# Moving the next group's "dt" and "x4" stages to the end of the current group, between the two halves of the final layer norm

A Trainium2 kernel in raw Bass, reviewed for correctness before it was run.

## The reference

~~~python
import numpy as np
import jax
import jax.numpy as jnp
def _softmax(x, axis=-1):
    return jax.nn.softmax(x, axis=axis)
def _gelu(x):
    return jax.nn.gelu(x, approximate=True)
def _silu(x):
    return jax.nn.silu(x)
def _sigmoid(x):
    return jax.nn.sigmoid(x)
def _layernorm(x, axis=-1, eps=1e-05):
    m = jnp.mean(x, axis=axis, keepdims=True)
    v = jnp.var(x, axis=axis, keepdims=True)
    return (x - m) / jnp.sqrt(v + eps)
def _scatter_add(tgt, idx, src, axis=0):
    return tgt.at[idx].add(src)
def _segment_sum(src, seg, n):
    return jax.ops.segment_sum(src, seg, n)
kernel_name = 'mk_seq_postln_d1_jaxref_r8_f0b19b'
def setup_inputs(seed: int=0):
    np.random.seed(seed)
    _w = jnp.asarray
    def _L0_attn_setup():
        import jax, jax.numpy as jnp
        import numpy as np
        D_MODEL = 256
        EXPAND = 2
        D_INNER = EXPAND * D_MODEL
        D_SSM = D_INNER
        D_STATE = 128
        NGROUPS = 1
        HEADDIM = 64
        NHEADS = D_SSM // HEADDIM
        D_CONV = 4
        CHUNK = 32
        CONV_DIM = D_SSM + 2 * NGROUPS * D_STATE
        D_IN_PROJ = 2 * D_INNER + 2 * NGROUPS * D_STATE + NHEADS
        EPS = 1e-05
        def silu(x):
            return x * jax.nn.sigmoid(x)
        def softplus(x):
            return jnp.log1p(jnp.exp(-jnp.abs(x))) + jnp.maximum(x, 0)
        def segsum(x):
            T = x.shape[-1]
            xe = jnp.broadcast_to(x[..., :, None], x.shape + (T,))
            mask_lo = jnp.tril(jnp.ones((T, T), dtype=bool), k=-1)
            xe = jnp.where(mask_lo, xe, 0.0)
            s = jnp.cumsum(xe, axis=-2)
            mask = jnp.tril(jnp.ones((T, T), dtype=bool), k=0)
            return jnp.where(mask, s, -jnp.inf)
        def ssd(x, A, B, C, chunk_size):
            b, s, h, p = x.shape
            c = s // chunk_size
            resh = lambda m: m.reshape((b, c, chunk_size) + m.shape[2:])
            x, A, B, C = (resh(x), resh(A), resh(B), resh(C))
            A = jnp.transpose(A, (0, 3, 1, 2))
            A_cumsum = jnp.cumsum(A, axis=-1)
            L = jnp.exp(segsum(A))
            Y_diag = jnp.einsum('bclhn,bcshn,bhcls,bcshp->bclhp', C, B, L, x)
            decay_states = jnp.exp(A_cumsum[..., -1:] - A_cumsum)
            states = jnp.einsum('bclhn,bhcl,bclhp->bchpn', B, decay_states, x)
            init = jnp.zeros_like(states[:, :1])
            states = jnp.concatenate([init, states], axis=1)
            A_last = jnp.pad(A_cumsum[:, :, :, -1], ((0, 0), (0, 0), (1, 0)))
            decay_chunk = jnp.exp(segsum(A_last))
            new_states = jnp.einsum('bhzc,bchpn->bzhpn', decay_chunk, states)
            states, final_state = (new_states[:, :-1], new_states[:, -1])
            state_decay_out = jnp.exp(A_cumsum)
            Y_off = jnp.einsum('bclhn,bchpn,bhcl->bclhp', C, states, state_decay_out)
            Y = (Y_diag + Y_off).reshape(b, s, h, p)
            return (Y, final_state)
        key = jax.random.key(seed)
        ks = jax.random.split(key, 8)
        u = jax.random.normal(ks[0], (2, 512, D_MODEL), dtype=jnp.float32)
        W_in = jax.random.normal(ks[1], (D_MODEL, D_IN_PROJ), dtype=jnp.float32) * D_MODEL ** (-0.5)
        conv_w = jax.random.uniform(ks[2], (D_CONV, CONV_DIM), dtype=jnp.float32, minval=-0.1, maxval=0.1)
        conv_b = jnp.zeros((CONV_DIM,), dtype=jnp.float32)
        dt = jnp.exp(jax.random.uniform(ks[3], (NHEADS,)) * (np.log(0.1) - np.log(0.001)) + np.log(0.001))
        dt = jnp.clip(dt, 0.0001)
        dt_bias = dt + jnp.log(jnp.expm1(dt))
        A_log = jnp.log(jax.random.uniform(ks[4], (NHEADS,), minval=1.0, maxval=16.0))
        D = jnp.ones((NHEADS,), dtype=jnp.float32)
        norm_scale = jnp.ones((D_SSM,), dtype=jnp.float32)
        W_out = jax.random.normal(ks[5], (D_INNER, D_MODEL), dtype=jnp.float32) * D_INNER ** (-0.5)
        return {'u': u, 'W_in': W_in, 'conv_w': conv_w, 'conv_b': conv_b, 'dt_bias': dt_bias, 'A_log': A_log, 'D': D, 'norm_scale': norm_scale, 'W_out': W_out}
    _L0_attn_in = _L0_attn_setup()
    def _L0_ffn_setup():
        import jax, jax.numpy as jnp
        import numpy as np
        BLOCK_SIZE = 32
        HIDDEN_SIZE = 256
        MLP_DIM = 2048
        NVFP4_LUT = jnp.array([0.0, 0.5, 1.0, 1.5, 2.0, 3.0, 4.0, 6.0, 0.0, -0.5, -1.0, -1.5, -2.0, -3.0, -4.0, -6.0], dtype=jnp.float32)
        def dequant_nvfp4(W_packed, scales, block=BLOCK_SIZE):
            N = W_packed.shape[0]
            low = W_packed & 15
            high = W_packed >> 4 & 15
            idx = jnp.stack([low, high], axis=-1).reshape(N, -1)
            vals = NVFP4_LUT[idx]
            K = vals.shape[1]
            vals = vals.reshape(N, K // block, block) * scales[:, :, None]
            return vals.reshape(N, K)
        key = jax.random.key(seed)
        ks = jax.random.split(key, 7)
        x = jax.random.normal(ks[0], (4, 32, HIDDEN_SIZE), dtype=jnp.float32)
        gate_W_packed = jax.random.randint(ks[1], (MLP_DIM, HIDDEN_SIZE // 2), 0, 32, dtype=jnp.int32)
        gate_scales = jax.random.uniform(ks[2], (MLP_DIM, HIDDEN_SIZE // BLOCK_SIZE), dtype=jnp.float32) * 0.1 + 0.001
        up_W_packed = jax.random.randint(ks[3], (MLP_DIM, HIDDEN_SIZE // 2), 0, 32, dtype=jnp.int32)
        up_scales = jax.random.uniform(ks[4], (MLP_DIM, HIDDEN_SIZE // BLOCK_SIZE), dtype=jnp.float32) * 0.1 + 0.001
        down_W_packed = jax.random.randint(ks[5], (HIDDEN_SIZE, MLP_DIM // 2), 0, 32, dtype=jnp.int32)
        down_scales = jax.random.uniform(ks[6], (HIDDEN_SIZE, MLP_DIM // BLOCK_SIZE), dtype=jnp.float32) * 0.1 + 0.001
        return {'x': x, 'gate_W_packed': gate_W_packed, 'gate_scales': gate_scales, 'up_W_packed': up_W_packed, 'up_scales': up_scales, 'down_W_packed': down_W_packed, 'down_scales': down_scales}
    _L0_ffn_in = _L0_ffn_setup()
    _d = {'L0_attn_u': _L0_attn_in['u'], 'L0_attn_W_in': _L0_attn_in['W_in'], 'L0_attn_conv_w': _L0_attn_in['conv_w'], 'L0_attn_conv_b': _L0_attn_in['conv_b'], 'L0_attn_dt_bias': _L0_attn_in['dt_bias'], 'L0_attn_A_log': _L0_attn_in['A_log'], 'L0_attn_D': _L0_attn_in['D'], 'L0_attn_norm_scale': _L0_attn_in['norm_scale'], 'L0_attn_W_out': _L0_attn_in['W_out'], 'L0_ffn_gate_W_packed': _L0_ffn_in['gate_W_packed'], 'L0_ffn_gate_scales': _L0_ffn_in['gate_scales'], 'L0_ffn_up_W_packed': _L0_ffn_in['up_W_packed'], 'L0_ffn_up_scales': _L0_ffn_in['up_scales'], 'L0_ffn_down_W_packed': _L0_ffn_in['down_W_packed'], 'L0_ffn_down_scales': _L0_ffn_in['down_scales']}
    _x0 = _d['L0_attn_u']
    _d['L0_attn_u'] = jax.random.normal(jax.random.fold_in(jax.random.key(seed), 1), (16, 256, 256), dtype=_x0.dtype)
    del _x0
    return _d
def reference(L0_attn_u, L0_attn_W_in, L0_attn_conv_w, L0_attn_conv_b, L0_attn_dt_bias, L0_attn_A_log, L0_attn_D, L0_attn_norm_scale, L0_attn_W_out, L0_ffn_gate_W_packed, L0_ffn_gate_scales, L0_ffn_up_W_packed, L0_ffn_up_scales, L0_ffn_down_W_packed, L0_ffn_down_scales):
    def _L0_attn_ref(u, W_in, conv_w, conv_b, dt_bias, A_log, D, norm_scale, W_out):
        import jax, jax.numpy as jnp
        import numpy as np
        D_MODEL = 256
        EXPAND = 2
        D_INNER = EXPAND * D_MODEL
        D_SSM = D_INNER
        D_STATE = 128
        NGROUPS = 1
        HEADDIM = 64
        NHEADS = D_SSM // HEADDIM
        D_CONV = 4
        CHUNK = 32
        CONV_DIM = D_SSM + 2 * NGROUPS * D_STATE
        D_IN_PROJ = 2 * D_INNER + 2 * NGROUPS * D_STATE + NHEADS
        EPS = 1e-05
        def silu(x):
            return x * jax.nn.sigmoid(x)
        def softplus(x):
            return jnp.log1p(jnp.exp(-jnp.abs(x))) + jnp.maximum(x, 0)
        def segsum(x):
            T = x.shape[-1]
            xe = jnp.broadcast_to(x[..., :, None], x.shape + (T,))
            mask_lo = jnp.tril(jnp.ones((T, T), dtype=bool), k=-1)
            xe = jnp.where(mask_lo, xe, 0.0)
            s = jnp.cumsum(xe, axis=-2)
            mask = jnp.tril(jnp.ones((T, T), dtype=bool), k=0)
            return jnp.where(mask, s, -jnp.inf)
        def ssd(x, A, B, C, chunk_size):
            b, s, h, p = x.shape
            c = s // chunk_size
            resh = lambda m: m.reshape((b, c, chunk_size) + m.shape[2:])
            x, A, B, C = (resh(x), resh(A), resh(B), resh(C))
            A = jnp.transpose(A, (0, 3, 1, 2))
            A_cumsum = jnp.cumsum(A, axis=-1)
            L = jnp.exp(segsum(A))
            Y_diag = jnp.einsum('bclhn,bcshn,bhcls,bcshp->bclhp', C, B, L, x)
            decay_states = jnp.exp(A_cumsum[..., -1:] - A_cumsum)
            states = jnp.einsum('bclhn,bhcl,bclhp->bchpn', B, decay_states, x)
            init = jnp.zeros_like(states[:, :1])
            states = jnp.concatenate([init, states], axis=1)
            A_last = jnp.pad(A_cumsum[:, :, :, -1], ((0, 0), (0, 0), (1, 0)))
            decay_chunk = jnp.exp(segsum(A_last))
            new_states = jnp.einsum('bhzc,bchpn->bzhpn', decay_chunk, states)
            states, final_state = (new_states[:, :-1], new_states[:, -1])
            state_decay_out = jnp.exp(A_cumsum)
            Y_off = jnp.einsum('bclhn,bchpn,bhcl->bclhp', C, states, state_decay_out)
            Y = (Y_diag + Y_off).reshape(b, s, h, p)
            return (Y, final_state)
        b, s, _ = u.shape
        zxbcdt = u @ W_in
        z, xBC, dt = jnp.split(zxbcdt, [D_INNER, D_INNER + D_SSM + 2 * NGROUPS * D_STATE], axis=-1)
        xp = jnp.pad(xBC, ((0, 0), (D_CONV - 1, 0), (0, 0)))
        conv = conv_b
        for i in range(D_CONV):
            conv = conv + xp[:, i:i + s, :] * conv_w[i]
        xBC = silu(conv)
        x, B, C = jnp.split(xBC, [D_SSM, D_SSM + NGROUPS * D_STATE], axis=-1)
        x = x.reshape(b, s, NHEADS, HEADDIM)
        dt = softplus(dt + dt_bias)
        A = -jnp.exp(A_log)
        Bh = jnp.broadcast_to(B[:, :, None, :], (b, s, NHEADS, D_STATE))
        Ch = jnp.broadcast_to(C[:, :, None, :], (b, s, NHEADS, D_STATE))
        y, _final = ssd(x * dt[..., None], A * dt, Bh, Ch, CHUNK)
        y = y + x * D[None, None, :, None]
        y = y.reshape(b, s, D_SSM)
        y = y * silu(z)
        var = jnp.mean(jnp.square(y), axis=-1, keepdims=True)
        y = y * jax.lax.rsqrt(var + EPS) * norm_scale
        return y @ W_out
    def _L0_ffn_ref(x, gate_W_packed, gate_scales, up_W_packed, up_scales, down_W_packed, down_scales):
        import jax, jax.numpy as jnp
        import numpy as np
        BLOCK_SIZE = 32
        HIDDEN_SIZE = 256
        MLP_DIM = 2048
        NVFP4_LUT = jnp.array([0.0, 0.5, 1.0, 1.5, 2.0, 3.0, 4.0, 6.0, 0.0, -0.5, -1.0, -1.5, -2.0, -3.0, -4.0, -6.0], dtype=jnp.float32)
        def dequant_nvfp4(W_packed, scales, block=BLOCK_SIZE):
            N = W_packed.shape[0]
            low = W_packed & 15
            high = W_packed >> 4 & 15
            idx = jnp.stack([low, high], axis=-1).reshape(N, -1)
            vals = NVFP4_LUT[idx]
            K = vals.shape[1]
            vals = vals.reshape(N, K // block, block) * scales[:, :, None]
            return vals.reshape(N, K)
        B, S, H = x.shape
        xt = x.reshape(B * S, H)
        Wg = dequant_nvfp4(gate_W_packed, gate_scales)
        Wu = dequant_nvfp4(up_W_packed, up_scales)
        Wd = dequant_nvfp4(down_W_packed, down_scales)
        gate = jnp.einsum('th,nh->tn', xt, Wg)
        up = jnp.einsum('th,nh->tn', xt, Wu)
        gelu = jnp.tanh(0.7978845608028654 * (gate + 0.044715 * gate ** 3)) * gate * 0.5 + gate * 0.5
        inter = gelu * up
        out = jnp.einsum('tn,hn->th', inter, Wd)
        return out.reshape(B, S, H)
    x = L0_attn_u
    x = _layernorm(x + _L0_attn_ref(x, L0_attn_W_in, L0_attn_conv_w, L0_attn_conv_b, L0_attn_dt_bias, L0_attn_A_log, L0_attn_D, L0_attn_norm_scale, L0_attn_W_out), axis=-1)
    x = _layernorm(x + _L0_ffn_ref(x, L0_ffn_gate_W_packed, L0_ffn_gate_scales, L0_ffn_up_W_packed, L0_ffn_up_scales, L0_ffn_down_W_packed, L0_ffn_down_scales), axis=-1)
    return x
_drawn_inputs = setup_inputs
def setup_inputs(seed=0):
    import zlib
    import numpy as np
    out = dict(_drawn_inputs(seed))
    spreads = {'L0_attn_conv_b': (0.0, 0.1), 'L0_attn_D': (1.0, 0.2), 'L0_attn_norm_scale': (1.0, 0.2)}
    factors = {}
    for name, (base, spread) in spreads.items():
        noise = np.random.default_rng([zlib.crc32(name.encode()), seed]).standard_normal(out[name].shape)
        drawn = base * np.exp(spread * noise) if base else spread * noise
        out[name] = jnp.asarray(drawn.astype(out[name].dtype))
    for name, factor in factors.items():
        out[name] = (out[name] * factor).astype(out[name].dtype)
    return out
~~~

## The kernel before

This version passed the check below.

Parts that the change does not touch are left out, as marked.

~~~python
from contextlib import ExitStack
import concourse.bass as bass
from concourse import mybir
ALU = mybir.AluOpType
ACT = mybir.ActivationFunctionType
F32 = mybir.dt.float32
F32R = mybir.dt.float32r
I32 = mybir.dt.int32
U16 = mybir.dt.uint16
BF16 = mybir.dt.bfloat16
P = 128
EPS = 1e-5
QUARTER_BITS = 124 << 7
USES = (["uT0", "uT1", "dt", "x4", "x5", "x0", "z0", "x1", "z1", "x2", "z2", "x3", "z3", "CB0", "XT0",
         "D0a", "D0b", "Y0", "XT1", "D1a", "D1b", "Y1", "Yoff0", "CB1", "gT0", "XT2", "D2a", "D2b",
         "op0", "gT1", "Y2", "XT3", "D3a", "D3b", "op1", "gT2", "Y3", "Yoff1", "op2", "gT3", "op3"])
CONV_ORDER = (4, 5, 0, 1, 2, 3)
SLOTS = [["dt", "x4"], ["x5", "x0", "z0"], ["x1", "z1"], ["x2", "z2"], ["x3", "z3"], ["CB0", "R0", "XT0"],
         ["D0"], ["R1", "Y0", "XT1"], ["D1"], ["R2", "Y1", "CB1", "gT0", "XT2"], ["D2"],
         ["R3", "op0", "gT1", "Y2", "XT3"], ["D3"], ["op1", "gT2", "Y3"], ["op2", "gT3"], ["op3", "ln1"], ["ln2"]]
BEFORE_H = [n for n, slot in enumerate(SLOTS) if "op0" in slot][0]
def stages(kind, units, slots):
    order, at = [], 0
    for n, slot in enumerate(SLOTS):
        order += [("mixer", name) for name in slot]
        upto = min((n + 1) * len(units) // slots, len(units))
        order += [(kind, r) for r in units[at:upto]]
        at = upto
    return order
def split_name(name):
    kind = name.rstrip("0123456789")
    return kind, int(name[len(kind):] or 0)
class Signal:
    def __init__(self, sem, per, base=0, step=1):
        self.sem, self.per, self.base, self.step = sem, per, base, step
    def at(self, group, k):
        return group * (self.per * self.step) + (self.base + k) * self.step
def wait(eng, signal, group, k):
    value = signal.at(group, k)
    if not isinstance(value, int) or value > 0:
        eng.wait_ge(signal.sem, value)
def mamba_ffn_kernel(nc, u, W_in, conv_w, conv_b, dt_bias, A_log, D, norm_scale, W_out,
                     gate_p, gate_s, up_p, up_s, down_p, down_s, out):
    BATCH, SEQ, DM = u.shape
    DI = norm_scale.shape[0]
    H = D.shape[0]
    HP = DI // H
    NIN = W_in.shape[1]
    FF = gate_p.shape[0]
    TOK = 512
    NT = TOK // P
    GROUPS = BATCH * SEQ // TOK
    KT = DM // P
    JT = DI // P
    CT = (NIN - H - DI) // P
    NF = FF // P
    UNITS = 12
    X0, DT0 = DI, NIN - H
    assert (SEQ, TOK // SEQ, KT, JT, CT, NF) == (256, 2, 2, 4, 6, 16)
    u_v = u.rearrange("b s d -> (b s) d").rearrange("(g t p) d -> g p t d", t=NT, p=P)
    out_v = out.rearrange("b s d -> (b s) d").rearrange("(g t p) d -> g p t d", t=NT, p=P)
    with ExitStack() as ctx:
        def sb(name, shape, dt=F32):
            return ctx.enter_context(nc.sbuf_tensor(name, shape, dt))
        def sig(name, per, base=0, step=1):
            return Signal(ctx.enter_context(nc.semaphore(name)), per, base, step)
# ... lines 67 to 117 left out
        MB = [ctx.enter_context(nc.psum_tensor(f"mixer{b}", [P, 512], F32)) for b in range(4)]
        GB = ctx.enter_context(nc.psum_tensor("gate_bank", [P, 512], F32))
        UB = ctx.enter_context(nc.psum_tensor("up_bank", [P, 512], F32))
        OB = [ctx.enter_context(nc.psum_tensor(f"down{b}", [P, 512], F32)) for b in range(2)]
        per_bank = [len(USES[b::4]) for b in range(4)]
        bank_ready = [sig(f"mixer{b}_ready", per_bank[b], base=1 if b == 0 else 0) for b in range(4)]
        rows_in = sig("rows_in", 0, step=16)
        small_in = sig("small_in", 0, step=16)
# ... lines 126 to 167 left out
        def wait_ready(eng, use, g):
            s, k = ready(use)
            wait(eng, s, g, k)
        read_by = {"uT0": (uT_l, 1), "uT1": (uT_l, 2), "dt": (dt_step, 2)}
        for n, c in enumerate(CONV_ORDER):
            read_by[f"x{c}"] = (conv, 3 * n + 3)
        for q in range(2):
            read_by[f"CB{q}"], read_by[f"Yoff{q}"] = (cb_ok, q + 1), (y_step, 8 * q + 6)
        for t in range(4):
            read_by |= {f"z{t}": (zs_ok, t + 1), f"XT{t}": (x_ok, t + 1), f"D{t}a": (dec_ok, 2 * t + 1),
                        f"D{t}b": (dec_ok, 2 * t + 2), f"Y{t}": (y_step, (2, 5, 10, 13)[t]),
                        f"gT{t}": (gT_l, t + 1), f"op{t}": (r_ok, t + 1)}
        def wait_bank(eng, use, g):
            n = USES.index(use)
            if n >= 4:
                s, k = read_by[USES[n - 4]]
                wait(eng, s, g, k)
            else:
                s, k = read_by[USES[n::4][-1]]
                wait(eng, s, g - 1, k)
        def f32(ap):
            return ap.bitcast(F32)
        def run(g, last, mixer, ffn, prep=None):
            if prep:
                order = stages("prep", range(2, UNITS + 1), BEFORE_H)
            else:
                order = stages("unit", range(NF), len(SLOTS) - 1)
            for kind, item in order:
                if kind == "mixer":
                    mixer(item, g)
                elif kind == "prep":
                    prep(item)
                else:
                    ffn(kind, item, g - 1)
            if not prep:
                ffn("down", NF - 2, g - 1)
            if not last:
                mixer("uT", g + 1)
            ffn("F1", 0, g)
            if not prep:
                ffn("down", NF - 1, g - 1)
                ffn("final", 0, g - 1)
        def run_end(ffn):
            for n in range(NF):
                ffn("unit", n, GROUPS - 1)
            for n in (NF - 2, NF - 1):
                ffn("down", n, GROUPS - 1)
            ffn("final", 0, GROUPS - 1)
        def prep_dst(n, a):
            kind, i = n // 4, n % 4
            if kind < 2:
                return [w[:, a, i * 512:(i + 1) * 512].rearrange("p (q m) -> p q m", q=4)
                        for w in ((wg_hi, wg_lo), (wu_hi, wu_lo))[kind]]
            t0 = 8 * (i % 2) + a
            return [w[:, t0:t0 + 7:2, (i // 2) * P:(i // 2 + 1) * P] for w in (wd_hi, wd_lo)]
        block = ctx.enter_context(nc.Block())
        @block.sync
        def _(sp):
            def load_codes(n):
                if n >= 2:
                    wait(sp, cstep, 0, 8 * (n - 1))
                kind, i = n // 4, n % 4
                if kind < 2:
                    src = (gate_p, up_p)[kind].rearrange("(b p a) j -> p b (a j)", p=P, a=2)[:, 2 * i:2 * i + 2, :]
                    dst = raw[:, n % 2, :].rearrange("p (b j) -> p b j", b=2)
                else:
                    src = down_p.rearrange("(t p) j -> p t j", p=P)[:, i // 2, (i % 2) * 512:(i % 2) * 512 + 512]
                    dst = raw[:, n % 2, :]
                sp.dma_start(dst, src).then_inc(codes_in[n % 2].sem, 16)
            def load_scales(sc, src, landed):
                sp.dma_start(sc[:, :].rearrange("p (b c) -> p b c", b=NF // 2),
                             src.rearrange("(b p a) c -> p b (a c)", p=P, a=2)).then_inc(landed.sem, 16)
            load_codes(0)
            load_scales(g_sc, gate_s, gsc_in)
            sp.dma_start(rows[0:24, :], conv_w.rearrange("i (c p) -> (i c) p", p=P)).then_inc(rows_in.sem, 16)
            sp.dma_start(rows[24:30, :], conv_b.rearrange("(c p) -> c p", p=P)).then_inc(rows_in.sem, 16)
            sp.dma_start(rows[30:34, :], norm_scale.rearrange("(c p) -> c p", p=P)).then_inc(rows_in.sem, 16)
            sp.dma_start(u_sb[:, :, :], u_v[0]).then_inc(u_in.sem, 16)
            sp.dma_start(win_raw, W_in.rearrange("(k p) n -> p k n", p=P)).then_inc(win_in.sem, 16)
            for dst, src in ((dtb, dt_bias), (a_neg, A_log), (d_bc, D)):
                sp.dma_start(dst[:, :], src.partition_broadcast(P)).then_inc(small_in.sem, 16)
            load_codes(1)
            load_scales(u_sc, up_s, sc_in)
            sp.dma_start(d_sc[:, :, :], down_s.rearrange("(t p) b -> p t b", p=P)).then_inc(sc_in.sem, 16)
            sp.dma_start(wout_raw, W_out.rearrange("(j p) d -> p j d", p=P)).then_inc(wout_in.sem, 16)
            for n in range(2, UNITS):
                load_codes(n)
            def wait_for(*rises):
                values = [s.at(g, k) for s, g, k in rises]
# ... lines 257 to 266 left out
            def keep_h(f):
                wait_for((h_ok, f, 4), *([(stored, f, 0)] if not isinstance(f, int) or f > 0 else []))
                sp.dma_start(h_res[:, :, :], h_sb[:, :, :]).then_inc(hres_ok.sem, 16)
            load_u(1)
            keep_h(0)
            with sp.Fori(1, GROUPS - 1) as g:
                load_u(g + 1)
                store(g - 1)
                keep_h(g)
            store(GROUPS - 2)
            keep_h(GROUPS - 1)
            store(GROUPS - 1)
            wait(sp, stored, GROUPS - 1, 1)
        @block.tensor
        def _(pe):
            def mm3(dst, left, right, first, last):
                (lh, ll), (rh, rl) = left, right
                nc.tensor.matmul(dst, lh, rh, start=first, stop=False, skip_group_check=True)
                nc.tensor.matmul(dst, lh, rl, start=False, stop=False, skip_group_check=True)
                return nc.tensor.matmul(dst, ll, rh, start=False, stop=last, skip_group_check=True)
            def dt_product(t):
                c = 2 * H * t
                for k in range(KT):
                    nc.tensor.matmul(bank("dt")[:, c:c + 2 * H], uT_hi[:, k, t * P:(t + 1) * P],
                                     wdt[:, k, :, :].rearrange("p a h -> p (a h)"), start=k == 0, stop=False,
                                     skip_group_check=True)
                    mm = nc.tensor.matmul(bank("dt")[:, c:c + H], uT_lo[:, k, t * P:(t + 1) * P], wdt[:, k, 0, :],
                                          start=False, stop=k == KT - 1, skip_group_check=True)
                return mm
            def mixer(name, g):
                kind, i = split_name(name)
                if kind == "uT":
# ... lines 299 to 306 left out
                elif kind == "x":
                    if i == 4:
                        wait(pe, uT_l, g, 2)
                        wait_bank(pe, "dt", g)
                    use, c0 = f"x{i}", X0 + i * P
                    wait_bank(pe, use, g)
# ... lines 313 to 319 left out
                    if i == 4:
                        dt_mm.then_inc(ready("dt")[0].sem, 1)
                elif kind == "z":
                    use = f"z{i}"
# ... lines 324 to 388 left out
            def down(n, f):
                wait(pe, in_l, f, n + 1)
                for t in range(NT):
                    mm = mm3(OB[t // 2][:, (t % 2) * DM:(t % 2 + 1) * DM],
                             [x[:, n % 2, t * P:(t + 1) * P] for x in (in_hi, in_lo)],
                             [w[:, n, :] for w in (wd_hi, wd_lo)], n == 0 and t % 2 == 0, n == NF - 1)
                mm.then_inc(down_ok.sem, 1)
            def ffn(kind, n, f):
                if kind == "F1":
                    wait(pe, h_ok, f, 4)
                    if isinstance(f, int) and f == 0:
                        pe.wait_ge(wt_lo.sem, 2 * UNITS)
                    else:
# ... lines 402 to 409 left out
                        wait(pe, hT_l, f, 2)
                    for wh, wl, b, done, read in ((wg_hi, wg_lo, GB, G_ready, gelu_ok),
                                                  (wu_hi, wu_lo, UB, U_ready, inter_ok)):
                        if n:
                            wait(pe, read, f, n)
                        for k in range(KT):
                            mm = mm3(b[:, :], [w[:, k, n * P:(n + 1) * P] for w in (wh, wl)],
                                     [x[:, k, :] for x in (hT_hi, hT_lo)], k == 0, k == KT - 1)
                        mm.then_inc(done.sem, 1)
                    if n >= 2:
                        down(n - 2, f)
                elif kind == "down":
                    down(n, f)
            def first_mixer(name, g):
                if name == "x4":
                    pe.wait_ge(win_ok.sem, 3)
                if name == "op0":
                    pe.wait_ge(wout_ok.sem, 1)
                mixer(name, g)
            def prep(step):
                n = step - 1
                if n < 0:
                    return
                wait(pe, deq, 0, 2 * n + 2)
                for a, (b, done) in enumerate(((GB, G_ready), (UB, U_ready))):
                    if n:
                        pe.wait_ge(wt_lo.sem, 2 * n - 1 + a)
                    for q in range(4):
                        mm = nc.tensor.matmul(b[:, q * P:(q + 1) * P], wdq[:, a, q * P:(q + 1) * P], ident[:, :],
                                              start=q == 0, stop=False, skip_group_check=True)
                    mm.then_inc(done.sem, 1)
                for a, (b, done) in enumerate(((GB, G_ready), (UB, U_ready))):
                    pe.wait_ge(wt_hi.sem, 2 * n + a + 1)
                    nc.tensor.matmul(b[:, :], minus_ident_r[:, :], prep_dst(n, a)[0], start=False, stop=True,
                                     skip_group_check=True).then_inc(done.sem, 1)
            pe.wait_ge(consts.sem, 5)
            pe.wait_ge(rows_in.sem, 16 * 3)
            nc.tensor.transpose(MB[0][:, 0:34], rows, ident[0:34, 0:34]).then_inc(bank_ready[0].sem, 1)
            pe.wait_ge(crt.sem, 5)
            mixer("uT", 0)
            prep(1)
            run(0, False, first_mixer, ffn, prep)
            with pe.Fori(1, GROUPS - 1) as g:
                run(g, False, mixer, ffn)
            run(GROUPS - 1, True, mixer, ffn)
            run_end(ffn)
        @block.scalar
        def _(act):
            def tanh(n, g):
                c = CONV_ORDER[n]
                wait(act, conv, g, 3 * n + 3)
                wait(act, ssq_ok, g - 1, NT)
                if n >= 2:
                    wait(act, xbc_ok, g, n - 1)
                nc.scalar.activation(y[:, n % 2, :], xbc[:, c, :], ACT.Tanh).then_inc(x_tanh.sem, 1)
            def mixer(name, g):
                kind, i = split_name(name)
                if kind == "uT":
                    wait_ready(act, "D3b", g - 1)
                    for k in range(KT):
                        wait_ready(act, f"uT{k}", g)
                        nc.scalar.activation(uT_hi[:, k, :], bank(f"uT{k}")[:, :], ACT.Copy).then_inc(uT_h.sem, 1)
                elif kind == "x":
                    n = CONV_ORDER.index(i)
                    wait_ready(act, f"x{i}", g)
                    wait_ready(act, "XT3", g - 1)
                    nc.scalar.activation(xbc[:, i, :], bank(f"x{i}")[:, :], ACT.Identity,
                                         bias=chan[:, 24 + i:25 + i],
                                         scale=chan[:, 18 + i:19 + i]).then_inc(conv0.sem, 1)
                    if n == 0:
                        wait(act, dt_step, g, 3)
                        nc.scalar.activation(dte[:, :], dte[:, :], ACT.Exp).then_inc(dt_exp.sem, 1)
                    for m in (() if n < 2 else (0, 1) if n == 2 else (n - 1,)):
                        tanh(m, g)
                elif kind == "z":
                    if i == NT - 1:
                        tanh(CT - 1, g)
                    wait_ready(act, f"z{i}", g)
                    wait_ready(act, f"gT{i}", g - 1)
                    wait(act, ssq_ok, g - 1, i + 1)
                    nc.scalar.activation(zs[:, i, :], bank(f"z{i}")[:, :], ACT.Tanh, scale=0.5)\
                        .then_inc(z_tanh.sem, 1)
                elif kind == "CB":
# ... lines 493 to 520 left out
            def inter_hi(n, f):
# ... lines 522 to 524 left out
                nc.scalar.activation(in_hi[:, n % 2, :], act_sb[:, n % 2, :], ACT.Copy).then_inc(in_h.sem, 1)
            def ffn(kind, n, f):
                if kind == "F1":
                    for k, (b, done) in enumerate(((GB, G_ready), (UB, U_ready))):
                        wait(act, done, f, 1)
                        nc.scalar.activation(hT_hi[:, k, :], b[:, :], ACT.Copy).then_inc(hT_h.sem, 1)
                elif kind == "unit":
                    if n:
                        inter_hi(n - 1, f)
                    wait(act, G_ready, f, n + 2)
                    if n >= 2:
                        wait(act, in_l, f, n - 1)
                    nc.scalar.activation(act_sb[:, n % 2, :], GB[:, :], ACT.Gelu_apprx_tanh).then_inc(gelu_ok.sem, 1)
                elif kind == "down" and n == NF - 2:
                    inter_hi(NF - 1, f)
            def prep(step):
                n = step - 1
                if n < 0:
                    return
                for part, signal in ((0, wt_hi), (1, wt_lo)):
                    for a, (b, done) in enumerate(((GB, G_ready), (UB, U_ready))):
                        act.wait_ge(done.sem, 2 * n + 1 + part)
                        nc.scalar.activation(prep_dst(n, a)[part], b[:, :].rearrange("p (q m) -> p q m", q=4),
                                             ACT.Copy).then_inc(signal.sem, 1)
            def first_mixer(name, g):
                if name == "x4":
                    act.wait_ge(crt.sem, 5)
                    act.wait_ge(win_ok.sem, 3)
                if name == "x1":
                    act.wait_ge(wsc.sem, 4)
                    nc.scalar.activation(wout_hi[:, :, :], wout_raw, ACT.Copy).then_inc(wout_top.sem, 1)
                if name == "z2":
                    act.wait_ge(wout_ok.sem, 1)
                mixer(name, g)
            act.wait_ge(win_in.sem, 16)
            for k in range(KT):
                nc.scalar.activation(win_hi[:, k, :], win_raw[:, k, :], ACT.Copy).then_inc(win_top.sem, 1)
            nc.scalar.activation(wdt[:, :, 0, :], win_raw[:, :, DT0:NIN], ACT.Copy).then_inc(win_top.sem, 1)
            mixer("uT", 0)
            act.wait_ge(small_in.sem, 16 * 3)
            nc.scalar.activation(a_neg[:, :], a_neg[:, :], ACT.Exp).then_inc(a_exp.sem, 1)
            prep(1)
            run(0, False, first_mixer, ffn, prep)
            with act.Fori(1, GROUPS - 1) as g:
                run(g, False, mixer, ffn)
            run(GROUPS - 1, True, mixer, ffn)
            run_end(ffn)
        @block.vector
        def _(dve):
            tt, ts, stt = nc.vector.tensor_tensor, nc.vector.tensor_scalar, nc.vector.scalar_tensor_tensor
            def head(ap):
                return ap.rearrange("p (h c) -> p h c", h=H)
            def silu(n, g):
                c = CONV_ORDER[n]
                wait(dve, x_tanh, g, n + 1)
                stt(xbc[:, c, :], y[:, n % 2, :], 1.0, xbc[:, c, :], ALU.add, ALU.mult).then_inc(xbc_ok.sem, 1)
            def dt_chain(k, g):
                if k:
                    wait(dve, dt_step, g, k)
                flat = dt_sb[:, :, :].rearrange("p t h -> p (t h)")
                by_head = dtx[:, :].rearrange("p (t h) -> p t h", t=NT)
                parts = bank("dt")[:, 0:2 * NT * H].rearrange("p (t h) -> p t h", t=NT)
                if k == 0:
                    wait_ready(dve, "dt", g)
                    ins = tt(by_head, parts[:, :, 0:H], dtb[:, :].unsqueeze(1).to_broadcast([P, NT, H]), ALU.add)
                elif k == 1:
                    ins = tt(by_head, parts[:, :, H:2 * H], by_head, ALU.add)
                elif k == 2:
                    ins = stt(dte[:, :], dtx[:, :], -1.0, dtx[:, :], ALU.mult, ALU.min)
                elif k == 3:
                    ins = ts(dtx[:, :], dtx[:, :], 0.0, None, ALU.max)
                elif k == 4:
                    wait(dve, dt_exp, g, 1)
                    ins = ts(dtp[:, :], dte[:, :], 2.0, None, ALU.add)
                elif k == 5:
                    ins = nc.vector.reciprocal(dtp[:, :], dtp[:, :])
                elif k == 6:
                    ins = tt(dts[:, :], dte[:, :], dtp[:, :], ALU.mult)
                elif k == 7:
                    ins = tt(dtq[:, :], dts[:, :], dts[:, :], ALU.mult)
                elif k == 8:
                    ins = ts(dtp[:, :], dtq[:, :], 1.0 / 17, None, ALU.mult)
                elif k <= 15:
                    ins = stt(dtp[:, :], dtp[:, :], 1.0 / (33 - 2 * k), dtq[:, :], ALU.add, ALU.mult)
# ... lines 609 to 619 left out
                ins.then_inc(dA_ok.sem if k == 20 else dt_step.sem, 1)
            def mixer(name, g):
                kind, i = split_name(name)
                if kind == "uT":
                    for k in range(KT):
                        wait(dve, uT_h, g, k + 1)
                        tt(uT_lo[:, k, :], bank(f"uT{k}")[:, :], f32(uT_hi[:, k, :]), ALU.subtract)\
                            .then_inc(uT_l.sem, 1)
                elif kind == "dt":
                    for k in range(3):
                        dt_chain(k, g)
# ... lines 631 to 701 left out
                    wait_ready(dve, f"op{i}", g)
                    wait(dve, rms_step, g, 3 * i + 3)
                    stt(h_sb[:, i, :], bank(f"op{i}")[:, 0:DM], rms[:, i:i + 1], u_sb[:, i, :],
                        ALU.mult, ALU.add).then_inc(r_ok.sem, 1)
                elif name == "ln1":
                    norm_stats(h_sb, bn6, mv, (r_ok, ln_bn, ln_mv), g)
                elif name == "ln2":
                    norm_apply(h_sb, mv, lnr, (ln_mv, ln_pow, h_ok), g)
            def norm_stats(x, six, two, signals, g):
                summed, stats, moments = signals
                for t in range(NT):
                    wait(dve, summed, g, t + 1)
                    nc.vector.bn_stats(six[:, t, :], x[:, t, :]).then_inc(stats.sem, 1)
                for t in range(NT):
                    dve.wait_ge(consts.sem, 5)
                    wait(dve, stats, g, t + 1)
                    nc.vector.bn_aggr(two[:, t, :], six[:, t, :]).then_inc(moments.sem, 1)
            def norm_apply(x, two, rs, signals, g):
                moments, power, done = signals
                wait(dve, moments, g, 4)
                wait(dve, power, g, 2)
                for t in range(NT):
                    ts(x[:, t, :], x[:, t, :], two[:, t, 0:1], rs[:, t:t + 1], ALU.subtract, ALU.mult)\
                        .then_inc(done.sem, 1)
            def inter_lo(n, f):
                wait(dve, in_h, f, n + 1)
                tt(in_lo[:, n % 2, :], act_sb[:, n % 2, :], f32(in_hi[:, n % 2, :]), ALU.subtract)\
                    .then_inc(in_l.sem, 1)
            def ffn(kind, n, f):
                if kind == "F1":
                    for k, b in enumerate((GB, UB)):
                        wait(dve, hT_h, f, k + 1)
                        tt(hT_lo[:, k, :], b[:, :], f32(hT_hi[:, k, :]), ALU.subtract).then_inc(hT_l.sem, 1)
                elif kind == "unit":
                    if n:
                        inter_lo(n - 1, f)
                    wait(dve, gelu_ok, f, n + 1)
                    wait(dve, U_ready, f, n + 2)
                    tt(act_sb[:, n % 2, :], UB[:, :], act_sb[:, n % 2, :], ALU.mult).then_inc(inter_ok.sem, 1)
                elif kind == "down" and n == NF - 2:
                    inter_lo(NF - 1, f)
                elif kind == "final":
                    wait(dve, down_ok, f, NF)
                    wait(dve, hres_ok, f, 1)
                    for t in range(NT):
                        tt(h_res[:, t, :], OB[t // 2][:, (t % 2) * DM:(t % 2 + 1) * DM], h_res[:, t, :],
                           ALU.add).then_inc(o_sum.sem, 1)
                    norm_stats(h_res, fbn6, fmv, (o_sum, o_bn, o_mv), f)
                    norm_apply(h_res, fmv, flnr, (o_mv, o_pow, o_ok), f)
            def prep(n):
                if n >= UNITS:
                    return
                src = raw16[:, n % 2, :]
                c2 = code.rearrange("p a j -> p (a j)")
                o2 = other.rearrange("p a j -> p (a j)")
                s0 = 8 * n
                dve.wait_ge(codes_in[n % 2].sem, 16 * (n // 2 + 1))
                if n:
                    wait(dve, deq, 0, 2 * n)
                ts(code[:, 0, :], src, 7, 6, ALU.bitwise_and, ALU.logical_shift_left).then_inc(cstep.sem, 1)
                ts(code[:, 1, :], src, 0x70, 2, ALU.bitwise_and, ALU.logical_shift_left).then_inc(cstep.sem, 1)
                wait(dve, cstep, 0, s0 + 2)
                ts(c2, c2, QUARTER_BITS, None, ALU.bitwise_or).then_inc(cstep.sem, 1)
                wait(dve, cstep, 0, s0 + 3)
                ts(o2.bitcast(BF16), c2.bitcast(BF16), 2.0, -0.25, ALU.mult, ALU.add).then_inc(cstep.sem, 1)
                wait(dve, cstep, 0, s0 + 4)
                tt(c2.bitcast(BF16), c2.bitcast(BF16), o2.bitcast(BF16), ALU.min).then_inc(cstep.sem, 1)
                wait(dve, cstep, 0, s0 + 5)
                ts(other[:, 0, :], src, 8, 12, ALU.bitwise_and, ALU.logical_shift_left).then_inc(cstep.sem, 1)
                ts(other[:, 1, :], src, 0x80, 8, ALU.bitwise_and, ALU.logical_shift_left).then_inc(cstep.sem, 1)
                wait(dve, cstep, 0, s0 + 7)
                tt(c2, c2, o2, ALU.bitwise_or).then_inc(cstep.sem, 1)
            def first_mixer(name, g):
                if name == "dt":
                    dve.wait_ge(a_exp.sem, 1)
                    ts(a_neg[:, :], a_neg[:, :], -1.0, None, ALU.mult).then_inc(a_ready.sem, 1)
                    dve.wait_ge(a_ready.sem, 1)
                if name == "x0":
                    dve.wait_ge(wout_in.sem, 16)
                    for j in range(JT):
                        ts(wout_raw[:, j, :], wout_raw[:, j, :], chan[:, 30 + j:31 + j], None, ALU.mult)\
                            .then_inc(wsc.sem, 1)
                if name == "x2":
                    dve.wait_ge(wout_top.sem, 1)
                    tt(wout_lo[:, :, :], wout_raw, f32(wout_hi[:, :, :]), ALU.subtract).then_inc(wout_ok.sem, 1)
                if name == "op0":
                    dve.wait_ge(U_ready.sem, 2 * UNITS - 1)
                mixer(name, g)
            dve.wait_ge(consts.sem, 5)
            nc.vector.tensor_copy(tri_r[:, :], tri[:, :]).then_inc(crt.sem, 1)
            ts(after_r[:, :], tri[:, :], -1.0, 1.0, ALU.mult, ALU.add).then_inc(crt.sem, 1)
            ts(minus_ident_r[:, :], ident[:, :], -1.0, None, ALU.mult).then_inc(crt.sem, 1)
            prep(0)
            dve.wait_ge(bank_ready[0].sem, 1)
            ts(chan[:, 0:30], MB[0][:, 0:30], 0.5, None, ALU.mult).then_inc(crt.sem, 1)
            nc.vector.tensor_copy(chan[:, 30:34], MB[0][:, 30:34]).then_inc(crt.sem, 1)
            dve.wait_ge(crt.sem, 5)
            for k in range(KT):
                dve.wait_ge(win_top.sem, k + 1)
                tt(win_lo[:, k, :], win_raw[:, k, :], f32(win_hi[:, k, :]), ALU.subtract).then_inc(win_ok.sem, 1)
            dve.wait_ge(win_top.sem, 3)
            tt(wdt[:, :, 1, :], win_raw[:, :, DT0:NIN], f32(wdt[:, :, 0, :]), ALU.subtract).then_inc(win_ok.sem, 1)
            mixer("uT", 0)
            prep(1)
            prep(2)
            run(0, False, first_mixer, ffn, lambda n: prep(n + 1))
            with dve.Fori(1, GROUPS - 1) as g:
                run(g, False, mixer, ffn)
            run(GROUPS - 1, True, mixer, ffn)
            run_end(ffn)
        @block.gpsimd
        def _(pool):
            tt, ts = nc.gpsimd.tensor_tensor, nc.gpsimd.tensor_scalar
            def rsqrt(dst, tmp, var, least, signal, g, k, n):
                tt(tmp, var, least, ALU.add).then_inc(signal.sem, 1)
                wait(pool, signal, g, k)
                tt(dst, tmp, half[:, 0:n], ALU.pow).then_inc(signal.sem, 1)
            def mixer(name, g):
                kind, i = split_name(name)
                if kind == "R":
                    if i:
                        wait_ready(pool, f"D{i - 1}b", g)
                    else:
                        wait_ready(pool, "z3", g)
                    wait(pool, dA_ok, g, 1)
                    mask = tri[:, :].unsqueeze(1).to_broadcast([P, H, P])
                    for R, step in ((R_hi, dA_hi), (R_lo, dA_lo)):
                        ins = tt(R, mask, f32(step[:, i, :]).unsqueeze(2).to_broadcast([P, H, P]), ALU.mult)
                    ins.then_inc(R_ok.sem, 1)
                elif kind == "gT":
                    wait(pool, ssq_ok, g, i + 1)
                    tt(ms[:, i:i + 1], ssq[:, i:i + 1], inv_di[:, :], ALU.mult).then_inc(rms_step.sem, 1)
                    wait(pool, rms_step, g, 3 * i + 1)
                    rsqrt(rms[:, i:i + 1], rms_v[:, i:i + 1], ms[:, i:i + 1], eps4[:, :], rms_step, g,
                          3 * i + 2, 1)
                elif name == "ln1":
                    wait(pool, ln_mv, g, 4)
                    rsqrt(lnr[:, :], lnv[:, :], mv[:, :, 1], eps[:, :], ln_pow, g, 1, NT)
            def ffn(kind, n, f):
                if kind == "final":
                    wait(pool, o_mv, f, 4)
                    rsqrt(flnr[:, :], flnv[:, :], fmv[:, :, 1], eps[:, :], o_pow, f, 1, NT)
            def prep(n):
                if n == UNITS:
                    return
                sc = (g_sc[:, (n % 4) * 32:(n % 4 + 1) * 32], u_sc[:, (n % 4) * 32:(n % 4 + 1) * 32],
                      d_sc[:, (n % 4) // 2, (n % 2) * 32:(n % 2 + 1) * 32])[n // 4]
                wait(pool, cstep, 0, 8 * n + 8)
                if n:
                    pool.wait_ge(U_ready.sem, 2 * n - 1)
                for a in range(2):
                    tt(wdq[:, a, :].rearrange("p (b k) -> p b k", b=32),
                       code[:, a, :].bitcast(BF16).rearrange("p (b k) -> p b k", b=32),
                       sc.unsqueeze(2).to_broadcast([P, 32, 16]), ALU.mult).then_inc(deq.sem, 1)
            nc.gpsimd.memset(ident[:, :], 0.0).then_inc(consts.sem, 1)
            nc.gpsimd.memset(tri[:, :], 1.0).then_inc(consts.sem, 1)
            nc.gpsimd.memset(half[:, :], -0.5)
            nc.gpsimd.memset(eps[:, :], EPS)
            nc.gpsimd.memset(eps4[:, :], 4 * EPS)
            nc.gpsimd.memset(inv_di[:, :], 1.0 / DI).then_inc(consts.sem, 1)
            pool.wait_ge(consts.sem, 3)
            nc.gpsimd.affine_select(out=ident[:, :], in_=ident[:, :], compare_op=ALU.not_equal, fill=1.0, base=0,
                                    pattern=[[-1, P]], channel_multiplier=1).then_inc(consts.sem, 1)
            nc.gpsimd.affine_select(out=tri[:, :], in_=tri[:, :], compare_op=ALU.is_ge, fill=0.0, base=0,
                                    pattern=[[1, P]], channel_multiplier=-1).then_inc(consts.sem, 1)
            pool.wait_ge(consts.sem, 5)
            pool.wait_ge(gsc_in.sem, 16)
            ts(g_sc[:, :], g_sc[:, :], 4.0, None, ALU.mult).then_inc(quad.sem, 1)
            pool.wait_ge(quad.sem, 1)
            prep(0)
            pool.wait_ge(sc_in.sem, 16 * 2)
            for sc in (u_sc[:, :], d_sc[:, :, :]):
                ts(sc, sc, 4.0, None, ALU.mult).then_inc(quad.sem, 1)
            pool.wait_ge(quad.sem, 3)
            prep(1)
            run(0, False, mixer, ffn, prep)
            with pool.Fori(1, GROUPS - 1) as g:
                run(g, False, mixer, ffn)
            run(GROUPS - 1, True, mixer, ffn)
            run_end(ffn)
_INS = ["L0_attn_u", "L0_attn_W_in", "L0_attn_conv_w", "L0_attn_conv_b", "L0_attn_dt_bias", "L0_attn_A_log",
        "L0_attn_D", "L0_attn_norm_scale", "L0_attn_W_out", "L0_ffn_gate_W_packed", "L0_ffn_gate_scales",
        "L0_ffn_up_W_packed", "L0_ffn_up_scales", "L0_ffn_down_W_packed", "L0_ffn_down_scales"]
_OUTS = [((16, 256, 256), "float32")]
def kernel(**inputs):
# ... lines 887 to 892 left out
    for name in _INS:
        a = _np.ascontiguousarray(inputs[name])
        arrays[f"in_{name}_dram"] = a
        args.append(nc.dram_tensor(f"in_{name}_dram", a.shape, _mybir.dt.from_np(a.dtype), kind="ExternalInput").ap())
    for i, (shape, dtype) in enumerate(_OUTS):
        dt = _mybir.dt.from_np(_np.dtype(dtype))
        args.append(nc.dram_tensor(f"out_{i}_dram", shape, dt, kind="ExternalOutput").ap())
    mamba_ffn_kernel(nc, *args)
# ... lines 901 to 904 left out
~~~

## The change

The final layer norm of a group makes VectorE wait for GpSimd's reciprocal square root between its statistics and its normalisation. The change splits "final" into two parts and puts the next group's "dt" and "x4" mixer stages between them, so VectorE has useful work during that wait. Slot 0 of the schedule becomes empty, and group 0's two stages are issued in the prologue on the engines that take part. The arithmetic is meant to stay the same.

~~~diff
--- before.py
+++ after.py
@@ -14,9 +14,9 @@
 USES = (["uT0", "uT1", "dt", "x4", "x5", "x0", "z0", "x1", "z1", "x2", "z2", "x3", "z3", "CB0", "XT0",
          "D0a", "D0b", "Y0", "XT1", "D1a", "D1b", "Y1", "Yoff0", "CB1", "gT0", "XT2", "D2a", "D2b",
          "op0", "gT1", "Y2", "XT3", "D3a", "D3b", "op1", "gT2", "Y3", "Yoff1", "op2", "gT3", "op3"])
 CONV_ORDER = (4, 5, 0, 1, 2, 3)
-SLOTS = [["dt", "x4"], ["x5", "x0", "z0"], ["x1", "z1"], ["x2", "z2"], ["x3", "z3"], ["CB0", "R0", "XT0"],
+SLOTS = [[], ["x5", "x0", "z0"], ["x1", "z1"], ["x2", "z2"], ["x3", "z3"], ["CB0", "R0", "XT0"],
          ["D0"], ["R1", "Y0", "XT1"], ["D1"], ["R2", "Y1", "CB1", "gT0", "XT2"], ["D2"],
          ["R3", "op0", "gT1", "Y2", "XT3"], ["D3"], ["op1", "gT2", "Y3"], ["op2", "gT3"], ["op3", "ln1"], ["ln2"]]
 BEFORE_H = [n for n, slot in enumerate(SLOTS) if "op0" in slot][0]
 def stages(kind, units, slots):
@@ -205,15 +205,21 @@
                 mixer("uT", g + 1)
             ffn("F1", 0, g)
             if not prep:
                 ffn("down", NF - 1, g - 1)
-                ffn("final", 0, g - 1)
+                ffn("final", 1, g - 1)
+            if not last:
+                mixer("dt", g + 1)
+                mixer("x4", g + 1)
+            if not prep:
+                ffn("final", 2, g - 1)
         def run_end(ffn):
             for n in range(NF):
                 ffn("unit", n, GROUPS - 1)
             for n in (NF - 2, NF - 1):
                 ffn("down", n, GROUPS - 1)
-            ffn("final", 0, GROUPS - 1)
+            ffn("final", 1, GROUPS - 1)
+            ffn("final", 2, GROUPS - 1)
         def prep_dst(n, a):
             kind, i = n // 4, n % 4
             if kind < 2:
                 return [w[:, a, i * 512:(i + 1) * 512].rearrange("p (q m) -> p q m", q=4)
@@ -447,8 +453,9 @@
             nc.tensor.transpose(MB[0][:, 0:34], rows, ident[0:34, 0:34]).then_inc(bank_ready[0].sem, 1)
             pe.wait_ge(crt.sem, 5)
             mixer("uT", 0)
             prep(1)
+            first_mixer("x4", 0)
             run(0, False, first_mixer, ffn, prep)
             with pe.Fori(1, GROUPS - 1) as g:
                 run(g, False, mixer, ffn)
             run(GROUPS - 1, True, mixer, ffn)
@@ -563,8 +570,9 @@
             mixer("uT", 0)
             act.wait_ge(small_in.sem, 16 * 3)
             nc.scalar.activation(a_neg[:, :], a_neg[:, :], ACT.Exp).then_inc(a_exp.sem, 1)
             prep(1)
+            first_mixer("x4", 0)
             run(0, False, first_mixer, ffn, prep)
             with act.Fori(1, GROUPS - 1) as g:
                 run(g, False, mixer, ffn)
             run(GROUPS - 1, True, mixer, ffn)
@@ -739,15 +747,16 @@
                     wait(dve, U_ready, f, n + 2)
                     tt(act_sb[:, n % 2, :], UB[:, :], act_sb[:, n % 2, :], ALU.mult).then_inc(inter_ok.sem, 1)
                 elif kind == "down" and n == NF - 2:
                     inter_lo(NF - 1, f)
-                elif kind == "final":
+                elif kind == "final" and n == 1:
                     wait(dve, down_ok, f, NF)
                     wait(dve, hres_ok, f, 1)
                     for t in range(NT):
                         tt(h_res[:, t, :], OB[t // 2][:, (t % 2) * DM:(t % 2 + 1) * DM], h_res[:, t, :],
                            ALU.add).then_inc(o_sum.sem, 1)
                     norm_stats(h_res, fbn6, fmv, (o_sum, o_bn, o_mv), f)
+                elif kind == "final":
                     norm_apply(h_res, fmv, flnr, (o_mv, o_pow, o_ok), f)
             def prep(n):
                 if n >= UNITS:
                     return
@@ -803,8 +812,10 @@
             tt(wdt[:, :, 1, :], win_raw[:, :, DT0:NIN], f32(wdt[:, :, 0, :]), ALU.subtract).then_inc(win_ok.sem, 1)
             mixer("uT", 0)
             prep(1)
             prep(2)
+            first_mixer("dt", 0)
+            first_mixer("x4", 0)
             run(0, False, first_mixer, ffn, lambda n: prep(n + 1))
             with dve.Fori(1, GROUPS - 1) as g:
                 run(g, False, mixer, ffn)
             run(GROUPS - 1, True, mixer, ffn)
@@ -837,9 +848,9 @@
                 elif name == "ln1":
                     wait(pool, ln_mv, g, 4)
                     rsqrt(lnr[:, :], lnv[:, :], mv[:, :, 1], eps[:, :], ln_pow, g, 1, NT)
             def ffn(kind, n, f):
-                if kind == "final":
+                if kind == "final" and n == 1:
                     wait(pool, o_mv, f, 4)
                     rsqrt(flnr[:, :], flnv[:, :], fmv[:, :, 1], eps[:, :], o_pow, f, 1, NT)
             def prep(n):
                 if n == UNITS:
~~~

## The check

The check is the build for the chip, then a run in the instruction-level simulator with its race detector on. The run must end, and the outputs must be finite and agree with the reference within bounds. The ways it can end:

A. it passes
B. a data race: two accesses to the same memory (SBUF, PSUM or DRAM) that nothing orders, a PSUM bank conflict among them
C. a semaphore race: a wait that different increments can meet, or an increment or clear that is not ordered with a wait and can change what the wait sees
D. deadlock or hang: instructions wait on each other for ever, whether the build finds the cycle, the simulator stops, or the run times out
E. NaN or inf turns up in an output or on the way
F. wrong values: finite, but they differ from the reference by more than the check allows
G. a read of memory that was never written or still holds another tile's data, or an access out of bounds
H. the build refuses the kernel: no space, an operand or instruction that the hardware rules do not allow, or a check of the builder such as low-precision accumulation
I. the chip stops the program with an error

## The review, before the run

**Order on each engine.** `GROUPS` is 16·256/512 = 8, so `run` executes for g = 0, for 1 to 6 in `Fori`, and for 7.
- PE and ACT do nothing for "final", so their instruction order is unchanged. "x4" of g+1 still comes after `down NF-1` and before the first unit.
- Pool takes no part in "dt" or "x4". It keeps its one rsqrt under `n == 1`.
- Only VectorE is reordered: `norm_apply` now follows "dt" and "x4".
- Group 0's prologue calls sit just before a run whose slot 0 is empty, so its order matches the old one.
- `SLOTS` keeps its length, so `stages` and `BEFORE_H` are unchanged.

**Deadlock.** VectorE's "x4" needs PE's product and ACT's conv start. ACT needs `dt_step` 3, which "dt" supplies first. None of these needs `o_ok`. `norm_apply` needs `o_mv` 4 and `o_pow` 2, and both can be met before it. No cycle is visible.

**Increment counts.** Each group still issues "dt", "x4", "final 1" and "final 2" once. The last run skips the next group's stages, and `run_end` calls both halves of "final". `o_sum`, `o_mv`, `o_pow`, `o_ok` and `dt_step` keep their counts per group.

**PSUM banks.** "dt" is use 2 and "x4" is use 3. Their `wait_bank` falls back to "op2" (`r_ok` 3) and "gT3" (`gT_l` 4) of the previous group, both already issued. PE order is the same, so there is no new conflict.

**SBUF.** "dt" and "x4" do not appear to touch `h_res`, `fmv` or `flnr`. The store still waits for the normalisation.

**One-time set-up: the least trusted place.** `run(0, False, first_mixer, ffn, prep)` passes `first_mixer` as `mixer`. The new tail `mixer("dt", g + 1)` therefore calls `first_mixer("dt", 1)`. VectorE's wrapper tests only the name:

`if name == "dt":` … `ts(a_neg[:, :], a_neg[:, :], -1.0, None, ALU.mult).then_inc(a_ready.sem, 1)`

- The prologue's `first_mixer("dt", 0)` turns exp(A_log) into -exp(A_log).
- The call at the end of run 0 negates it again, in place.
- Previously only "uT" of the next group went through the wrapper, and "uT" has no special case.
- From group 1 on the plain `mixer` runs, so `a_neg` stays positive for groups 1 to 7.
- The repeated "x4" calls on PE and ACT only add waits that are already satisfied.

The second `dve.wait_ge(a_ready.sem, 1)` is met by the first increment. The later read in `dt_chain` is still ordered, because its `dt_step` waits are met by VectorE instructions issued after the negation. A race report is unlikely.

**What the sign does.** The decay becomes growth.
- A lies in 1 to 16. Step sizes are near 0.001 to 0.1 before the N(0,1) projection, which raises their mean by about 1.5.
- `tri` and `R` span 128 tokens. A head with A = 10 and step 0.06 sums to about 10·0.06·1.55·127 ≈ 118.
- exp passes fp32's largest value near 88.7, so that head's decay is inf.
- Smaller heads can overflow when the carried state is multiplied by the second tile's growth, since the exponents add over 256 tokens. Squaring `y` overflows beyond an exponent of about 44.
- With eight heads and 14 affected sequences, at least one overflow is very likely.
- An inf then gives NaN through sums of opposite signs, through a high/low split that computes inf − inf, or through inf times an rms of 0. The layer norms carry it to the output.
- If every head happened to stay small, the outputs of 14 of the 16 batches would be finite and badly wrong.

**Numerics otherwise.** Group 0 is unaffected, and the split of "final" changes no arithmetic.

Chances: A 3%, B 3%, C 2%, D 2%, E 74%, F 14%, G 1%, H 1%, I 0%.

Forecast: E

## The result

The version produced NaN or inf.

~~~text
NonfiniteError: dt.float32@mixer1_set+384:[[512, 128], [1, 8]]_acted has 73 nonfinite elements, 7.12890625%
~~~

## The repair

A later version passed the same check. Against the failing version:

~~~diff
--- before.py
+++ after.py
@@ -775,19 +775,19 @@
                 ts(o2.bitcast(BF16), c2.bitcast(BF16), 2.0, -0.25, ALU.mult, ALU.add).then_inc(cstep.sem, 1)
                 wait(dve, cstep, 0, s0 + 4)
                 tt(c2.bitcast(BF16), c2.bitcast(BF16), o2.bitcast(BF16), ALU.min).then_inc(cstep.sem, 1)
                 wait(dve, cstep, 0, s0 + 5)
                 ts(other[:, 0, :], src, 8, 12, ALU.bitwise_and, ALU.logical_shift_left).then_inc(cstep.sem, 1)
                 ts(other[:, 1, :], src, 0x80, 8, ALU.bitwise_and, ALU.logical_shift_left).then_inc(cstep.sem, 1)
                 wait(dve, cstep, 0, s0 + 7)
                 tt(c2, c2, o2, ALU.bitwise_or).then_inc(cstep.sem, 1)
             def first_mixer(name, g):
-                if name == "dt":
+                if name == "dt" and g == 0:
                     dve.wait_ge(a_exp.sem, 1)
                     ts(a_neg[:, :], a_neg[:, :], -1.0, None, ALU.mult).then_inc(a_ready.sem, 1)
                     dve.wait_ge(a_ready.sem, 1)
                 if name == "x0":
                     dve.wait_ge(wout_in.sem, 16)
                     for j in range(JT):
                         ts(wout_raw[:, j, :], wout_raw[:, j, :], chan[:, 30 + j:31 + j], None, ALU.mult)\
                             .then_inc(wsc.sem, 1)
                 if name == "x2":
~~~

## Why

**The fault.** On PE, ACT and VectorE, group 0 is driven by `run(0, False, first_mixer, ffn, prep)`, with a VectorE lambda in place of `prep`. Inside `run`, the name `mixer` is therefore `first_mixer`. The change adds to `run`'s tail:

`mixer("dt", g + 1)`

With g = 0 this is `first_mixer("dt", 1)`. VectorE's wrapper tested only the stage name before doing one-time work on a resident constant:

`if name == "dt":`
`ts(a_neg[:, :], a_neg[:, :], -1.0, None, ALU.mult).then_inc(a_ready.sem, 1)`

**Order of events on VectorE.**
1. ACT applies `Exp` once to `a_neg`, leaving exp(A_log), which is positive.
2. The new prologue call `first_mixer("dt", 0)` negates it. Group 0 then runs with -exp(A_log), as the reference's `A = -jnp.exp(A_log)` requires.
3. The tail of run 0 calls `first_mixer("dt", 1)`, which negates the tile in place again. It is positive once more.
4. Every later run passes the plain `mixer`, so nothing restores the sign for groups 1 to 7.

Before the change, `run` called `mixer` for the next group only with `"uT"`, and no wrapper has a branch for that name. The wrapper's lack of a group test was harmless until then.

The waits in the wrapper do not catch this. `dve.wait_ge(a_ready.sem, 1)` was already met by the first negation.

**From sign to message.** With A positive, the sums of A·dt rise instead of falling, and exp of a sum above about 88.7 exceeds fp32. The access pattern has 128 rows of 8 columns, 1024 elements, and 73/1024 is the printed 7.12890625%. Eight columns match the eight heads. `dt.float32` is the data type, not the stage "dt".

The name `mixer1` is that of the PSUM tensor `MB[1]`. If `bank` follows the modulo-4 split of `per_bank`, its uses include `CB0`, index 13 in `USES`. The suffix `_acted` and the 8-column shape fit an `Exp` of per-head sums there, but ACT's "CB" branch is among the lines left out.

**The repair.** One line changes:

`if name == "dt" and g == 0:`

The prologue passes g = 0 and still negates. The tail of run 0 passes g = 1 and now goes straight to `mixer(name, g)`. `a_neg` is negated exactly once. This cures the cause: it clamps nothing and leaves the checker alone.

**What has nothing to do with it.** The repaired version keeps the split of "final", the empty first slot, the prologue calls and VectorE's new order, and it passes, so none of these was the fault. The repeated `first_mixer("x4", 1)` on PE and ACT only repeats waits already met. `x0`, `x2` and `op0` are not called from the tail.

**Not settled.** The message names no group. By the code, group 1 is the earliest that can be affected. Which heads and tokens make up the 73 elements is not shown, nor is the exact instruction, nor how far a NaN would have travelled had the run gone on.

## On a chip

Yes. The second negation is ordinary arithmetic that a chip would carry out just as written, so groups 1 to 7 would use growing decays and the output should be wrong or non-finite, and nothing in the code shown would flag it. This rests on the code; the Trainium skill's page "ScalarE: Activation LUTs" also describes exp as overflowing far positive.

## The review in hindsight

The review found the fault and chose the right letter. The deciding step was to substitute the argument of run 0 for the parameter: `run(0, False, first_mixer, ffn, prep)` makes the new tail call `first_mixer("dt", 1)`. It then read the wrapper and saw that it "tests only the name". The repair adds exactly the missing test of the group.

The comparison with the earlier code, that "uT" has no special case, explains why the same wrapper had passed until then.

The choice of E over F came from an estimate of how far the sums of A·dt could grow past 88.7. The message, which names 128 rows by 8 columns with 73 non-finite elements and the suffix `_acted`, agrees with overflow in the per-head exponentials. The review's example head and its step sizes were rough, and the run does not confirm those particular numbers. It also cleared the reordering of "final" and the bank waits, which the passing repair supports.

## What to carry to other kernels

When a stage is moved to run one trip ahead, substitute the real callable and the real trip number at each call site, above all in the first trip, where a wrapper with one-time set-up may stand in for the plain stage. An in-place set-up step whose repetition changes the result, such as a negation, is meant to run once, and a guard that tests just the stage name does not ensure that when the stage is called for more than one trip. A semaphore wait already met by the first execution does not reveal a second one. For a flipped sign ahead of an exponential, work out the size of the argument: it can turn a decay into an overflow.
